# A change to a kernel

A Trainium2 kernel in raw Bass for eight cores. Each change is traced through the code before it is run; then its result is given, and at the end why.

## The inputs

From the reference program:

~~~python
kernel_name = 'mk_seq_preln_d1_jaxref_2048_fac5c6'
def setup_inputs(seed: int = 0):
    np.random.seed(seed)
    _w = jnp.asarray
    def _L0_attn_setup():
        import jax, jax.numpy as jnp
        import numpy as np
        B, S, E, H, G = (2, 2048, 2048, 16, 4)
        D = E // H
        key = jax.random.key(seed)
        ks = jax.random.split(key, 7)
        scale = 1.0 / np.sqrt(E)
        x = jax.random.normal(ks[0], (B, S, E), dtype=jnp.float32)
        Wq = jax.random.normal(ks[1], (H, E, D), dtype=jnp.float32) * scale
        bq = jax.random.normal(ks[2], (H, D), dtype=jnp.float32) * 0.02
        Wk = jax.random.normal(ks[3], (G, E, D), dtype=jnp.float32) * scale
        bk = jax.random.normal(ks[4], (G, D), dtype=jnp.float32) * 0.02
        Wv = jax.random.normal(ks[5], (G, E, D), dtype=jnp.float32) * scale
        bv = jax.random.normal(ks[6], (G, D), dtype=jnp.float32) * 0.02
        return {'x': x, 'Wq': Wq, 'bq': bq, 'Wk': Wk, 'bk': bk, 'Wv': Wv, 'bv': bv}
    _L0_attn_in = _L0_attn_setup()
    def _L0_ffn_setup():
        import jax, jax.numpy as jnp
        import numpy as np
        EPS = 1e-08
        def rms_norm(x, eps=EPS):
            mean = jnp.mean(x, axis=-1, keepdims=True)
            var = jnp.var(x, axis=-1, keepdims=True)
            return (x - mean) / jnp.sqrt(var + eps)
        def activation_quant(x):
            s = 127.0 / jnp.max(jnp.abs(x), axis=-1, keepdims=True)
            return jnp.clip(jnp.round(s * x), -128, 127) / s
        def ternary_matmul(x, w):
            return jnp.matmul(x, jnp.sign(w).T)
        key = jax.random.key(seed)
        k0, k1, k2, k3 = jax.random.split(key, 4)
        B, S, D, H = (4, 2048, 2048, 8192)
        x = jax.random.normal(k0, (B, S, D), dtype=jnp.float32)
        W_g = jax.random.normal(k1, (H, D), dtype=jnp.float32) * 0.01
        W_u = jax.random.normal(k2, (H, D), dtype=jnp.float32) * 0.01
        W_d = jax.random.normal(k3, (D, H), dtype=jnp.float32) * 0.01
        return {'x': x, 'W_g': W_g, 'W_u': W_u, 'W_d': W_d}
    _L0_ffn_in = _L0_ffn_setup()
    _d = {
        "L0_attn_x": _L0_attn_in["x"],
        "L0_attn_Wq": _L0_attn_in["Wq"],
        "L0_attn_bq": _L0_attn_in["bq"],
        "L0_attn_Wk": _L0_attn_in["Wk"],
        "L0_attn_bk": _L0_attn_in["bk"],
        "L0_attn_Wv": _L0_attn_in["Wv"],
        "L0_attn_bv": _L0_attn_in["bv"],
        "L0_ffn_W_g": _L0_ffn_in["W_g"],
        "L0_ffn_W_u": _L0_ffn_in["W_u"],
        "L0_ffn_W_d": _L0_ffn_in["W_d"],
    }
    _x0 = _d["L0_attn_x"]
    _d["L0_attn_x"] = jax.random.normal(jax.random.fold_in(jax.random.key(seed), 1), (4, 4096, 2048), dtype=_x0.dtype)
    del _x0
    return _d
~~~

## The kernel

This version passes the check below.

~~~python
import numpy as np
import ml_dtypes
import concourse.bass as bass
import concourse.mybir as mybir
from concourse.bass_utils import run_bass_kernel_spmd
F32 = mybir.dt.float32
BF16 = mybir.dt.bfloat16
AX = mybir.AxisListType.X
AF = mybir.ActivationFunctionType
ALU = mybir.AluOpType
BF16NP = ml_dtypes.bfloat16
MAGIC = float(1.5 * 2 ** 23)
EXPC = 16.0
RSQ = float(1.0 / np.sqrt(128.0))
EPS1 = 1e-5
EPS2 = 1e-8
NT = 32
NO = 16
EC = 16
H = 16
G = 4
E = 2048
HT = 64
FH = 8192
NGRP = 2
GT = NO // NGRP
TOK = GT * 128
NQ = 4
DTILE = HT // 4
PERGRP = 2 * HT + NQ * DTILE
NW = NGRP * PERGRP
NSTG = 3
NSG = 4
NETB = 6
def build_program():
    nc = bass.Bass("TRN2", target_bir_lowering=False, dynamic_dma_scratch_size=8192)
    SEM = nc.alloc_semaphore
    d_x = nc.dram_tensor("x_tiles", [NT, 128, E], F32, kind="ExternalInput").ap()
    d_wq = nc.dram_tensor("wq_in", [EC, 128, H * 128], F32, kind="ExternalInput").ap()
    d_wkv = nc.dram_tensor("wkv_in", [EC, 128, 2 * G * 128], F32, kind="ExternalInput").ap()
    d_bq = nc.dram_tensor("bqT", [128, H], F32, kind="ExternalInput").ap()
    d_bk = nc.dram_tensor("bkT", [128, G], F32, kind="ExternalInput").ap()
    d_bv = nc.dram_tensor("bv_bcast", [128, G * 128], F32, kind="ExternalInput").ap()
    d_wg = nc.dram_tensor("w_g", [HT, 128, E], F32, kind="ExternalInput").ap()
    d_wu = nc.dram_tensor("w_u", [HT, 128, E], F32, kind="ExternalInput").ap()
    d_wd = nc.dram_tensor("w_d", [NQ * DTILE, 128, E], F32, kind="ExternalInput").ap()
    d_mask = nc.dram_tensor("mask_tab", [128, 1024], BF16, kind="ExternalInput").ap()
    d_identb = nc.dram_tensor("identb", [128, 128], BF16, kind="ExternalInput").ap()
    d_cst = nc.dram_tensor("cst", [128, 8], F32, kind="ExternalInput").ap()
    d_xln = nc.dram_tensor("xln_scr", [NO, 128, E], BF16).ap()
    d_x1 = nc.dram_tensor("x1_scr", [NO, 128, E], F32).ap()
    d_xq = nc.dram_tensor("xq_scr", [NO, 128, E], BF16).ap()
    d_out = nc.dram_tensor("out", [NO, 128, E], F32, kind="ExternalOutput").ap()
    S0 = (nc.sbuf_base + 31) // 32 * 32
    at = [S0]
    def const(name, shape, dt, size):
        t = nc.alloc_sbuf_tensor_at(name, shape, dt, offset=at[0])
        at[0] += (size + 31) // 32 * 32
        return t
    identb = const("identb_sb", [128, 128], BF16, 256)
    bqT = const("bqT_sb", [128, H], F32, 64)
    bkT = const("bkT_sb", [128, G], F32, 16)
    cst = const("cst_sb", [128, 8], F32, 32)
    stats = const("stats", [128, 24], F32, 96)
    st = const("st", [128, 32], F32, 128)
    qstats = const("qstats", [128, 24], F32, 96)
    qs = const("qs", [128, 16], F32, 64)
    rden = const("rden", [128, 4], F32, 16)
    W = S0 + 1536
    K = W + 65536
    V = K + 32768
    P = V + NT * G * 129 * 2
    assert at[0] <= W and P + 88064 <= nc.sbuf_usable_end
    def SB(name, cols, dt, off):
        return nc.alloc_sbuf_tensor_at(name, [128, cols], dt, offset=off)
    Wq = SB("Wq", EC * H * 128, BF16, W)
    Kt = [SB(f"Kt{g}", NT * 128, BF16, K + 8192 * g) for g in range(G)]
    Vt = SB("Vt", NT * G * 129, BF16, V)
    Wkv = SB("Wkv", EC * 1024, BF16, P)
    xst = [SB(f"xst{i}", E, F32, P + 32768 + 8192 * i) for i in range(3)]
    xtm = [SB(f"xln_tm{i}", E, BF16, P + 57344 + 4096 * i) for i in range(2)]
    xfm = [SB(f"xln_fm{i}", 2 * E, BF16, P + 65536 + 8192 * i) for i in range(2)]
    bvb = SB("bvb", G * 128, F32, P + 81920)
    msk = SB("msk", 1024, BF16, P + 83968)
    Q = [SB(f"Q{i}", H * 128, BF16, P + 4096 * i) for i in range(2)]
    etb = [SB(f"etb{i}", 1024, BF16, P + 8192 + 2048 * i) for i in range(NETB)]
    zt = SB("zt", E, F32, P + 20480)
    xqt = SB("xq_tm", E, BF16, P + 28672)
    xr = [SB(f"xr{i}", E, F32, P + 32768 + 8192 * i) for i in range(2)]
    xqf = [SB(f"xqf{i}", E, BF16, P + 49152 + 4096 * i) for i in range(2)]
    xlo = [SB(f"xlo{i}", E, BF16, P + 57344 + 4096 * i) for i in range(2)]
    xqT = SB("xqT", GT * E, BF16, W)
    stg = [SB(f"stg{i}", E, F32, W + 32768 + 8192 * i) for i in range(NSTG)]
    sg_at = [W + 57344, W + 61440, P + 65536, P + 69632]
    sg = [SB(f"sg{i}", E, BF16, sg_at[i]) for i in range(NSG)]
    pT = SB("pT", HT * TOK, BF16, K)
    gsb = [SB(f"g_sb{i}", TOK, BF16, P + 73728 + 2048 * i) for i in range(2)]
    x1s = [SB(f"x1s{i}", 512, F32, P + 77824 + 2048 * i) for i in range(4)]
    Wkv3 = Wkv[:].rearrange("p (c n) -> p c n", c=EC)
    Wq3 = Wq[:].rearrange("p (c n) -> p c n", c=EC)
    Vt4 = Vt[:].rearrange("p (t g d) -> p t g d", t=NT, g=G)
    xqT3 = xqT[:].rearrange("p (t n) -> p t n", t=GT)
    psum0 = (nc.psum_base, nc.psum_top)
    PS = nc.alloc_psum_tensor
    xtr = [PS(f"xtr{i}", [128, E], BF16) for i in range(2)]
    kvp = [PS(f"kvp{i}", [128, 512], F32) for i in range(4)]
    nc.psum_base, nc.psum_top = psum0
    s2 = [PS(f"s2_{i}", [128, 1024], F32) for i in range(2)]
    o_ps = PS("o_ps", [128, 1024], F32)
    qb = [PS(f"qb{i}", [128, 512], F32) for i in range(2)]
    nc.psum_base, nc.psum_top = psum0
    gps, ups = [], []
    for i in range(2):
        gps.append(PS(f"g_ps{i}", [128, TOK], F32))
        ups.append(PS(f"u_ps{i}", [128, TOK], F32))
    nc.psum_base, nc.psum_top = psum0
    dps = [PS(f"d_ps{i}", [128, 512], F32) for i in range(8)]
    def o_head(h):
        c = 512 * (h // 2) + 129 * (h % 2)
        return o_ps[:, c:c + 128], o_ps[:, c:c + 129]
    den = o_ps[:].rearrange("p (b c) -> p b c", b=2)[:, :, 0:258].rearrange(
        "p b (h d) -> p b h d", d=129)[:, :, :, 128:129]
    units = []
    for j in range(NO):
        for g in range(G):
            for i, kp in enumerate([j] + list(range(j))):
                units.append((j, g, i, kp))
    NU = len(units)
    def u0(j, g):
        return 2 * j * (j + 1) + g * (j + 1)
    fill = [("q", 0, g) for g in range(G)]
    for j in range(NO):
        for g in range(G):
            if g == 2 and j >= 2:
                fill += [("x", j - 2, 0), ("x", j - 2, 1)]
            if j + 1 < NO:
                fill.append(("q", j + 1, g))
    fill += [("x", j, half) for j in (NO - 2, NO - 1) for half in range(2)]
    nth = {f: m for m, f in enumerate(fill)}
    NF = len(fill)
    def atoms(j, i):
        n = j + 1
        return [a for a, where in enumerate((0, 0, n // 3, 2 * n // 3)) if where == i]
    c_in = SEM("consts_loaded")
    ones_ok = SEM("ones_set")
    wkv_in = SEM("wkv_loaded")
    wq_in = SEM("wq_loaded")
    x_in = [SEM(f"xst{i}_loaded") for i in range(3)]
    bn_ok = SEM("bn_stats_done")
    mv_ok = SEM("mean_var_done")
    sd_ok = SEM("std_done")
    rs_ok = SEM("rstd_done")
    nm_ok = SEM("negmr_done")
    norm_ok = SEM("xln_tm_done")
    xtr_ok = SEM("xtr_done")
    fm_ok = SEM("xln_fm_done")
    kvp_ok = SEM("kv_piece_done")
    vev_ok = SEM("v_evicted")
    kev_ok = SEM("k_evicted")
    xln_out = [SEM(f"xln_fm{i}_stored") for i in range(2)]
    xlo_in = [SEM(f"xlo{i}_loaded") for i in range(2)]
    xr_in = [SEM(f"xr{i}_loaded") for i in range(2)]
    fil_ok = SEM("fill_done")
    fev_ok = SEM("fill_evicted")
    s_ok = SEM("scores_done")
    exp_ok = SEM("exp_done")
    mk_ok = SEM("masked")
    pv_ok = SEM("pv_done")
    rd_ok = SEM("rden_done")
    x1_ok = SEM("x1_done")
    x1_out = [SEM(f"xr{i}_stored") for i in range(2)]
    bn2_ok = SEM("bn2_stats_done")
    mv2_ok = SEM("mean_var2_done")
    pool_ok = SEM("pool_step_done")
    z_ok = SEM("z_done")
    am_ok = SEM("absmax_done")
    ram_ok = SEM("absmax_recip_done")
    sc_ok = SEM("quant_scales_done")
    rnd_ok = SEM("z_rounded")
    xqt_ok = SEM("xq_tm_done")
    xq_out = [SEM(f"xqf{i}_stored") for i in range(2)]
    xqT_in = SEM("xqT_loaded")
    w_in = [SEM(f"stg{i}_loaded") for i in range(NSTG)]
    sg_ok = SEM("weights_signed")
    tile_ok = SEM("weight_tile_used")
    si_ok = SEM("silu_done")
    p_ok = SEM("p_done")
    d_ok = SEM("down_bank_done")
    ev_ok = SEM("out_slice_done")
    sl_in = [SEM(f"x1s{i}_loaded") for i in range(4)]
    o_out = [SEM(f"x1s{i}_stored") for i in range(4)]
    def used(n):
        grp, i = n // PERGRP, n % PERGRP
        return (PERGRP - NQ) * grp + i + 1 - max(0, i - 2 * HT + 1) // DTILE
    def w_src(n):
        i = n % PERGRP
        if i < 2 * HT:
            return (d_wg, d_wu)[i % 2][i // 2]
        return d_wd[i - 2 * HT]
    with nc.Block() as block:
        @block.sync
        def _(y):
            for sb_t, src in ((identb, d_identb), (bqT, d_bq), (bkT, d_bk), (cst, d_cst),
                              (bvb, d_bv), (msk, d_mask)):
                y.dma_start(out=sb_t[:], in_=src).then_inc(c_in, 16)
            for t in range(3):
                y.dma_start(out=xst[t][:], in_=d_x[t]).then_inc(x_in[t], 16)
            for t in range(NT):
                if t + 3 < NT:
                    y.wait_ge(norm_ok, t + 1)
                    y.dma_start(out=xst[t % 3][:], in_=d_x[t + 3]).then_inc(x_in[t % 3], 16)
                if t % 2 == 0:
                    j = t // 2
                    y.wait_ge(fm_ok, t + 1)
                    y.dma_start(out=d_xln[j], in_=xfm[j % 2][:, 0:E]).then_inc(xln_out[j % 2], 16)
            def load_xlo(j):
                y.wait_ge(xln_out[j % 2], 16 * (j // 2 + 1))
                y.dma_start(out=xlo[j % 2][:], in_=d_xln[j]).then_inc(xlo_in[j % 2], 16)
            def load_w(n):
                if n >= NSTG:
                    y.wait_ge(sg_ok, n - NSTG + 1)
                y.dma_start(out=stg[n % NSTG][:], in_=w_src(n)).then_inc(w_in[n % NSTG], 16)
            def store_xqf(j):
                y.wait_ge(fev_ok, nth["x", j, 1] + 1)
                y.dma_start(out=d_xq[j], in_=xqf[j % 2][:]).then_inc(xq_out[j % 2], 16)
            def load_xqT(grp):
                y.wait_ge(xq_out[0], 16 * GT // 2 * (grp + 1))
                y.wait_ge(xq_out[1], 16 * GT // 2 * (grp + 1))
                y.dma_start(out=xqT3, in_=d_xq[GT * grp:GT * grp + GT].transpose([1, 0, 2])
                            ).then_inc(xqT_in, 16)
            y.wait_ge(xtr_ok, NT)
            load_xlo(0)
            load_xlo(1)
            y.wait_ge(norm_ok, NT)
            for j in range(2):
                y.dma_start(out=xr[j][:], in_=d_x[2 * j]).then_inc(xr_in[j], 16)
            for j in range(NO):
                if j + 2 < NO:
                    y.wait_ge(fil_ok, nth["q", j, 3] + 1)
                    load_xlo(j + 2)
                if j >= 2:
                    store_xqf(j - 2)
                if j == NO - 1:
                    load_w(3)
                y.wait_ge(x1_ok, G * (j + 1))
                y.dma_start(out=d_x1[j], in_=xr[j % 2][:]).then_inc(x1_out[j % 2], 16)
                if j + 2 < NO:
                    y.wait_ge(x1_out[j % 2], 16 * (j // 2 + 1))
                    y.wait_ge(z_ok, j + 1)
                    y.dma_start(out=xr[j % 2][:], in_=d_x[2 * (j + 2)]).then_inc(xr_in[j % 2], 16)
                if j == NO - 2:
                    y.wait_ge(fil_ok, nth["q", NO - 1, 3] + 1)
                    for n in range(NSTG):
                        load_w(n)
                    load_xqT(0)
            store_xqf(NO - 2)
            for n in range(4, 7):
                load_w(n)
            store_xqf(NO - 1)
            for n in range(7, NW):
                if n == 2 * HT + 8:
                    y.wait_ge(tile_ok, 2 * HT)
                    load_xqT(1)
                load_w(n)
        @block.gpsimd
        def _(gp):
            gp.memset(Vt4[:, :, :, 128:129], 1.0).then_inc(ones_ok, 1)
            for c in range(EC):
                gp.dma_start(out=Wkv3[:, c, :], in_=d_wkv[c]).then_inc(wkv_in, 16)
            for c in range(EC):
                gp.wait_ge(fm_ok, c + 2)
                gp.dma_start(out=Wq3[:, c, :], in_=d_wq[c]).then_inc(wq_in, 16)
            gp.wait_ge(c_in, 16 * 6)
            for j in range(NO):
                k = 7 * j
                gp.wait_ge(mv2_ok, j + 1)
                gp.tensor_tensor(qs[:, 2:3], qs[:, 1:2], cst[:, 1:2], ALU.add).then_inc(pool_ok, 1)
                gp.wait_ge(pool_ok, k + 1)
                gp.tensor_tensor(qs[:, 3:4], qs[:, 2:3], cst[:, 0:1], ALU.pow).then_inc(pool_ok, 1)
                gp.wait_ge(pool_ok, k + 2)
                gp.tensor_tensor(qs[:, 4:5], qs[:, 3:4], qs[:, 3:4], ALU.mult).then_inc(pool_ok, 1)
                gp.wait_ge(pool_ok, k + 3)
                gp.tensor_tensor(qs[:, 5:6], qs[:, 4:5], qs[:, 1:2], ALU.mult).then_inc(pool_ok, 1)
                gp.wait_ge(pool_ok, k + 4)
                gp.tensor_tensor(qs[:, 6:7], qs[:, 5:6], cst[:, 2:3], ALU.add).then_inc(pool_ok, 1)
                gp.wait_ge(pool_ok, k + 5)
                gp.tensor_tensor(qs[:, 7:8], qs[:, 6:7], cst[:, 0:1], ALU.pow).then_inc(pool_ok, 1)
                gp.wait_ge(pool_ok, k + 6)
                gp.tensor_tensor(qs[:, 8:9], qs[:, 3:4], qs[:, 7:8], ALU.mult).then_inc(pool_ok, 1)
            def load_slice(s):
                if s >= 4:
                    gp.wait_ge(o_out[s % 4], 16 * (s // 4))
                grp, q, t = s // 32, s // 8 % 4, s % 8
                gp.dma_start(out=x1s[s % 4][:], in_=d_x1[GT * grp + t][:, 512 * q:512 * q + 512]
                             ).then_inc(sl_in[s % 4], 16)
            def store_slice(s):
                grp, q, t = s // 32, s // 8 % 4, s % 8
                gp.wait_ge(ev_ok, s + 1)
                gp.dma_start(out=d_out[GT * grp + t][:, 512 * q:512 * q + 512], in_=x1s[s % 4][:]
                             ).then_inc(o_out[s % 4], 16)
            gp.wait_ge(x1_out[0], 16 * NO // 2)
            gp.wait_ge(x1_out[1], 16 * NO // 2)
            gp.wait_ge(mk_ok, G * NO)
            NS = NGRP * NQ * 8
            for s in range(4):
                load_slice(s)
            for b in range(0, NS, 4):
                for s in range(b, b + 4):
                    store_slice(s)
                if b + 4 < NS:
                    for s in range(b + 4, b + 8):
                        load_slice(s)
            for i in range(4):
                gp.wait_ge(o_out[i], 16 * NS // 4)
        @block.vector
        def _(v):
            def bn(t):
                v.wait_ge(x_in[t % 3], 16 * (t // 3 + 1))
                for c in range(4):
                    i = v.bn_stats(stats[:, 6 * c:6 * c + 6], xst[t % 3][:, 512 * c:512 * c + 512])
                i.then_inc(bn_ok, 1)
                v.wait_ge(bn_ok, t + 1)
                v.bn_aggr(st[:, 8 * (t % 4):8 * (t % 4) + 2], stats[:]).then_inc(mv_ok, 1)
            def rstd(t):
                b = 8 * (t % 4)
                v.wait_ge(sd_ok, t + 1)
                v.reciprocal(st[:, b + 3:b + 4], st[:, b + 2:b + 3]).then_inc(rs_ok, 1)
                v.wait_ge(rs_ok, t + 1)
                v.tensor_scalar(st[:, b + 4:b + 5], st[:, b:b + 1], st[:, b + 3:b + 4], -1.0,
                                ALU.mult, ALU.mult).then_inc(nm_ok, 1)
            def fm(t):
                v.wait_ge(xtr_ok, t + 1)
                if t >= 4:
                    v.wait_ge(kvp_ok, 6 * (t // 2 - 1))
                    if t % 2 == 0:
                        v.wait_ge(xln_out[t // 2 % 2], 16 * (t // 4))
                v.tensor_copy(xfm[t // 2 % 2][:, E * (t % 2):E * (t % 2) + E], xtr[t % 2][:]
                              ).then_inc(fm_ok, 1)
            def vev(t):
                idx = 6 * (t // 2) + t % 2
                v.wait_ge(kvp_ok, idx + 1)
                v.tensor_tensor(Vt4[:, t, :, 0:128],
                                kvp[idx % 4][:].rearrange("p (g d) -> p g d", g=G),
                                bvb[:].rearrange("p (g d) -> p g d", g=G), ALU.add
                                ).then_inc(vev_ok, 1)
            for j in range(-2, NT // 2):
                for h in range(2):
                    if j >= 0:
                        if j == 0 and h == 0:
                            v.wait_ge(c_in, 16 * 6)
                            v.wait_ge(ones_ok, 1)
                        vev(2 * j + h)
                    if 2 * j + 4 + h < NT:
                        bn(2 * j + 4 + h)
                    if 0 <= 2 * j + 2 + h < NT:
                        fm(2 * j + 2 + h)
                    if 2 * j + 4 + h < NT:
                        rstd(2 * j + 4 + h)
            def q_evict(j, g):
                m = nth["q", j, g]
                v.wait_ge(fil_ok, m + 1)
                v.tensor_tensor(Q[j % 2][:, 512 * g:512 * g + 512].rearrange("p (h q) -> p h q", h=4),
                                qb[m % 2][:].rearrange("p (h q) -> p h q", h=4),
                                bqT[:, 4 * g:4 * g + 4].unsqueeze(2).broadcast_to([128, 4, 128]),
                                ALU.add).then_inc(fev_ok, 1)
            def xq_evict(j):
                for half in range(2):
                    m = nth["x", j, half]
                    v.wait_ge(fil_ok, m + 1)
                    if j >= 2 and half == 0:
                        v.wait_ge(xq_out[j % 2], 16 * (j // 2))
                    v.tensor_copy(xqf[j % 2][:, 1024 * half:1024 * half + 1024],
                                  qb[m % 2][:].bitcast(BF16)).then_inc(fev_ok, 1)
            def mask(j, g):
                v.wait_ge(exp_ok, u0(j, g) + 1)
                e = etb[u0(j, g) % NETB]
                v.tensor_tensor(e[:], e[:], msk[:], ALU.mult).then_inc(mk_ok, 1)
            def x1(j, g):
                v.wait_ge(pv_ok, u0(j, g) + j + 1)
                v.reciprocal(rden[:].rearrange("p (b h d) -> p b h d", b=2, d=1), den).then_inc(rd_ok, 1)
                v.wait_ge(rd_ok, G * j + g + 1)
                if g == 0:
                    v.wait_ge(xr_in[j % 2], 16 * (j // 2 + 1))
                for h in range(4):
                    cs = slice(512 * g + 128 * h, 512 * g + 128 * h + 128)
                    i = v.scalar_tensor_tensor(xr[j % 2][:, cs], o_head(h)[0], rden[:, h:h + 1],
                                               xr[j % 2][:, cs], ALU.mult, ALU.add)
                i.then_inc(x1_ok, 1)
            def quant(j, piece):
                x = xr[j % 2]
                if piece == 0:
                    v.wait_ge(x1_ok, G * (j + 1))
                    for c in range(4):
                        i = v.bn_stats(qstats[:, 6 * c:6 * c + 6], x[:, 512 * c:512 * c + 512])
                    i.then_inc(bn2_ok, 1)
                    v.wait_ge(bn2_ok, j + 1)
                    v.bn_aggr(qs[:, 0:2], qstats[:]).then_inc(mv2_ok, 1)
                elif piece == 1:
                    v.wait_ge(pool_ok, 7 * (j + 1))
                    v.tensor_scalar(zt[:], x[:], qs[:, 0:1], qs[:, 8:9],
                                    ALU.subtract, ALU.mult).then_inc(z_ok, 1)
                elif piece == 2:
                    v.wait_ge(z_ok, j + 1)
                    v.reduce_max(qs[:, 9:10], zt[:], axis=AX,
                                 apply_absolute_value=True).then_inc(am_ok, 1)
                    v.wait_ge(am_ok, j + 1)
                    v.reciprocal(qs[:, 10:11], qs[:, 9:10]).then_inc(ram_ok, 1)
                    v.tensor_scalar(qs[:, 12:13], qs[:, 9:10], float(1.0 / 127.0), None, ALU.mult)
                    v.wait_ge(ram_ok, j + 1)
                    v.tensor_scalar(qs[:, 11:12], qs[:, 10:11], 127.0, None,
                                    ALU.mult).then_inc(sc_ok, 1)
                else:
                    v.wait_ge(sc_ok, j + 1)
                    v.tensor_scalar(zt[:], zt[:], qs[:, 11:12], MAGIC,
                                    ALU.mult, ALU.add).then_inc(rnd_ok, 1)
                    v.wait_ge(rnd_ok, j + 1)
                    if j >= 1:
                        v.wait_ge(fil_ok, nth["x", j - 1, 1] + 1)
                    v.tensor_scalar(xqt[:], zt[:], MAGIC, qs[:, 12:13],
                                    ALU.subtract, ALU.mult).then_inc(xqt_ok, 1)
            for g in range(G):
                q_evict(0, g)
            for j in range(NO):
                for g in range(G):
                    mask(j, g)
                    if j >= 1:
                        quant(j - 1, g)
                    if g == 2 and j >= 2:
                        xq_evict(j - 2)
                    if j + 1 < NO:
                        q_evict(j + 1, g)
                    x1(j, g)
            xq_evict(NO - 2)
            for piece in range(4):
                quant(NO - 1, piece)
            xq_evict(NO - 1)
            for grp in range(NGRP):
                for ht in range(HT):
                    k, n = HT * grp + ht, PERGRP * grp + 2 * ht
                    v.wait_ge(tile_ok, used(n + 1))
                    v.wait_ge(si_ok, k + 1)
                    if k == 32:
                        for i in range(2):
                            v.wait_ge(x1_out[i], 16 * NO // 2)
                            v.wait_ge(xq_out[i], 16 * NO // 2)
                    v.tensor_tensor(pT[:, TOK * ht:TOK * ht + TOK], ups[ht % 2][:], gsb[ht % 2][:],
                                    ALU.mult).then_inc(p_ok, 1)
                for s in range(32 * grp, 32 * grp + 32):
                    v.wait_ge(d_ok, s + 1)
                    v.wait_ge(sl_in[s % 4], 16 * (s // 4 + 1))
                    v.tensor_tensor(x1s[s % 4][:], dps[s % 8][:], x1s[s % 4][:],
                                    ALU.add).then_inc(ev_ok, 1)
        @block.scalar
        def _(s):
            def norm(t):
                b = 8 * (t % 4)
                s.wait_ge(mv_ok, t + 1)
                s.activation(st[:, b + 2:b + 3], st[:, b + 1:b + 2], AF.Sqrt,
                             bias=cst[:, 1:2]).then_inc(sd_ok, 1)
                s.wait_ge(nm_ok, t + 1)
                if t >= 2:
                    s.wait_ge(xtr_ok, t - 1)
                s.activation(xtm[t % 2][:], xst[t % 3][:], AF.Identity, bias=st[:, b + 4:b + 5],
                             scale=st[:, b + 3:b + 4]).then_inc(norm_ok, 1)
            def kev(j, g):
                idx = 6 * j + 2 + g
                s.wait_ge(kvp_ok, idx + 1)
                s.activation(Kt[g][:, 256 * j:256 * j + 256], kvp[idx % 4][:, 0:256], AF.Identity,
                             bias=bkT[:, g:g + 1]).then_inc(kev_ok, 1)
            def sign(n):
                s.wait_ge(w_in[n % NSTG], 16 * (n // NSTG + 1))
                if n >= NSG:
                    grp, i = (n - NSG) // PERGRP, (n - NSG) % PERGRP - 2 * HT
                    if i >= 0 and i % DTILE == DTILE - 1:
                        s.wait_ge(d_ok, 32 * grp + 8 * (i // DTILE + 1))
                    else:
                        s.wait_ge(tile_ok, used(n - NSG))
                s.activation(sg[n % NSG][:], stg[n % NSTG][:], AF.Sign).then_inc(sg_ok, 1)
            s.wait_ge(c_in, 16 * 6)
            for j in range(-2, NT // 2):
                if 2 * j + 4 < NT:
                    norm(2 * j + 4)
                if j >= 0:
                    kev(j, 0)
                if 2 * j + 5 < NT:
                    norm(2 * j + 5)
                if j >= 0:
                    for g in range(1, G):
                        kev(j, g)
            for u, (j, g, i, kp) in enumerate(units):
                s.wait_ge(s_ok, u + 1)
                if u >= NETB:
                    s.wait_ge(pv_ok, u - NETB + 1)
                s.activation(etb[u % NETB][:], s2[u % 2][:], AF.Exp, bias=-EXPC,
                             scale=RSQ).then_inc(exp_ok, 1)
                if j == NO - 1 and i == j and g >= 1:
                    sign(g - 1)
            sign(3)
            for grp in range(NGRP):
                for ht in range(HT):
                    k, n = HT * grp + ht, PERGRP * grp + 2 * ht
                    s.wait_ge(tile_ok, used(n))
                    if k >= 2:
                        s.wait_ge(p_ok, k - 1)
                    s.activation(gsb[ht % 2][:], gps[ht % 2][:], AF.Silu).then_inc(si_ok, 1)
                    sign(n + NSG)
                    sign(n + NSG + 1)
                for n in range(PERGRP * grp + 2 * HT + NSG, min(NW, PERGRP * (grp + 1) + NSG)):
                    sign(n)
        @block.tensor
        def _(te):
            def tr(t):
                te.wait_ge(norm_ok, t + 1)
                if t >= 2:
                    te.wait_ge(fm_ok, t - 1)
                for c in range(EC):
                    i = te.transpose(xtr[t % 2][:, 128 * c:128 * c + 128],
                                     xtm[t % 2][:, 128 * c:128 * c + 128], identb[:])
                i.then_inc(xtr_ok, 1)
            def piece_free(idx):
                if idx >= 4:
                    j, i = (idx - 4) // 6, (idx - 4) % 6
                    if i < 2:
                        te.wait_ge(vev_ok, 2 * j + i + 1)
                    else:
                        te.wait_ge(kev_ok, 4 * j + i - 1)
            def v_piece(t):
                idx = 6 * (t // 2) + t % 2
                te.wait_ge(fm_ok, t + 1)
                piece_free(idx)
                for c in range(EC):
                    o = E * (t % 2) + 128 * c
                    i = te.matmul(kvp[idx % 4][:], xfm[t // 2 % 2][:, o:o + 128],
                                  Wkv3[:, c, 512:1024], start=(c == 0), stop=(c == EC - 1))
                i.then_inc(kvp_ok, 1)
            def k_piece(j, g):
                idx = 6 * j + 2 + g
                piece_free(idx)
                x2 = xfm[j % 2][:].rearrange("p (t n) -> p t n", t=2)
                for c in range(EC):
                    i = te.matmul(kvp[idx % 4][:, 0:256].rearrange("p (t n) -> p t n", t=2),
                                  Wkv3[:, c, 128 * g:128 * g + 128], x2[:, :, 128 * c:128 * c + 128],
                                  start=(c == 0), stop=(c == EC - 1))
                i.then_inc(kvp_ok, 1)
            te.wait_ge(c_in, 16 * 6)
            tr(0)
            tr(1)
            te.wait_ge(wkv_in, 16 * EC)
            for j in range(NT // 2):
                v_piece(2 * j)
                if 2 * j + 2 < NT:
                    tr(2 * j + 2)
                v_piece(2 * j + 1)
                k_piece(j, 0)
                if 2 * j + 3 < NT:
                    tr(2 * j + 3)
                for g in range(1, G):
                    k_piece(j, g)
            def bank_free(m):
                if m >= 2:
                    te.wait_ge(fev_ok, m - 1)
            def q_atom(j, g, a):
                m = nth["q", j, g]
                if a == 0:
                    bank_free(m)
                    te.wait_ge(xlo_in[j % 2], 16 * (j // 2 + 1))
                h = 4 * g + a
                for c in range(EC):
                    i = te.matmul(qb[m % 2][:, 128 * a:128 * a + 128], Wq3[:, c, 128 * h:128 * h + 128],
                                  xlo[j % 2][:, 128 * c:128 * c + 128],
                                  start=(c == 0), stop=(c == EC - 1))
                if a == 3:
                    i.then_inc(fil_ok, 1)
            def xq_tr(j):
                te.wait_ge(xqt_ok, j + 1)
                for half in range(2):
                    m = nth["x", j, half]
                    bank_free(m)
                    ps = qb[m % 2][:].bitcast(BF16)
                    for c in range(8):
                        cc = 8 * half + c
                        i = te.transpose(ps[:, 128 * c:128 * c + 128],
                                         xqt[:, 128 * cc:128 * cc + 128], identb[:])
                    i.then_inc(fil_ok, 1)
            def qk(u):
                j, g, i, kp = units[u]
                if i == 0:
                    te.wait_ge(fev_ok, nth["q", j, g] + 1)
                if u >= 2:
                    te.wait_ge(exp_ok, u - 1)
                for half in range(2):
                    kt = 2 * kp + half
                    ins = te.matmul(s2[u % 2][:, 512 * half:512 * half + 512],
                                    Kt[g][:, 128 * kt:128 * kt + 128],
                                    Q[j % 2][:, 512 * g:512 * g + 512], start=True, stop=True)
                ins.then_inc(s_ok, 1)
            def pv(u):
                j, g, i, kp = units[u]
                te.wait_ge(exp_ok, u + 1)
                if i == 0:
                    n = G * j + g
                    te.wait_ge(mk_ok, n + 1)
                    if n >= 1:
                        te.wait_ge(x1_ok, n)
                for half in range(2):
                    kt = 2 * kp + half
                    for h in range(4):
                        ins = te.matmul(o_head(h)[1],
                                        etb[u % NETB][:, 512 * half + 128 * h:512 * half + 128 * h + 128],
                                        Vt4[:, kt, g, :],
                                        start=(i == 0 and half == 0 and h % 2 == 0),
                                        stop=(i == j and half == 1 and h % 2 == 1))
                ins.then_inc(pv_ok, 1)
            te.wait_ge(vev_ok, NT)
            te.wait_ge(kev_ok, G * NT // 2)
            te.wait_ge(wq_in, 16 * EC)
            te.wait_ge(ones_ok, 1)
            for g in range(G):
                for a in range(4):
                    q_atom(0, g, a)
            qk(0)
            qk(1)
            for u, (j, g, i, kp) in enumerate(units):
                if i == 0 and g == 2 and j >= 2:
                    xq_tr(j - 2)
                if j + 1 < NO:
                    for a in atoms(j, i):
                        q_atom(j + 1, g, a)
                pv(u)
                if u + 2 < NU:
                    qk(u + 2)
            xq_tr(NO - 2)
            def w_tile(n):
                te.wait_ge(sg_ok, n + 1)
                return sg[n % NSG]
            for grp in range(NGRP):
                te.wait_ge(xqT_in, 16 * (grp + 1))
                for ht in range(HT):
                    k = HT * grp + ht
                    if k == 1:
                        xq_tr(NO - 1)
                    for which, ps in enumerate((gps[ht % 2], ups[ht % 2])):
                        n = PERGRP * grp + 2 * ht + which
                        w = w_tile(n)
                        if ht >= 2:
                            te.wait_ge((si_ok, p_ok)[which], k - 1)
                        elif grp == 1:
                            te.wait_ge(ev_ok, 32 * grp - 6 + 4 * ht + 2 * which)
                        elif ht == 1 and which == 0:
                            te.wait_ge(x1_ok, G * NO)
                        elif ht == 1:
                            te.wait_ge(fev_ok, NF)
                        for hf in range(2):
                            for c in range(EC):
                                i = te.matmul(
                                    ps[:, 512 * hf:512 * hf + 512].rearrange("p (t n) -> p t n", t=4),
                                    w[:, 128 * c:128 * c + 128],
                                    xqT3[:, 4 * hf:4 * hf + 4, 128 * c:128 * c + 128],
                                    start=(c == 0), stop=(c == EC - 1))
                        i.then_inc(tile_ok, 1)
                for q in range(NQ):
                    for it in range(DTILE):
                        n = PERGRP * grp + 2 * HT + DTILE * q + it
                        w = w_tile(n)
                        if q == 0:
                            te.wait_ge(p_ok, HT * grp + min(HT, 4 * it + 4))
                        for t in range(8):
                            if it == 0 and q == 0:
                                te.wait_ge((si_ok, p_ok)[t // 2 % 2], HT * grp + HT - 1 + t // 4)
                            elif it == 0:
                                te.wait_ge(ev_ok, 32 * grp + 8 * (q - 1) + t + 1)
                            for cc in range(4):
                                hc = 4 * it + cc
                                i = te.matmul(dps[t][:], pT[:, TOK * hc + 128 * t:TOK * hc + 128 * t + 128],
                                              w[:, 512 * cc:512 * cc + 512],
                                              start=(it == 0 and cc == 0),
                                              stop=(it == DTILE - 1 and cc == 3))
                            if it == DTILE - 1:
                                i.then_inc(d_ok, 1)
                        if it < DTILE - 1:
                            i.then_inc(tile_ok, 1)
    return nc
def _prep_inputs(x_b, par, shared):
    m = dict(shared)
    x = x_b.reshape(NO, 2, 128, E)
    m["x_tiles"] = np.ascontiguousarray(x[:, ::-1] if par else x).reshape(NT, 128, E)
    tab = np.zeros((128, 2, 4, 128), dtype=BF16NP)
    tri = (np.arange(128)[:, None] <= np.arange(128)[None, :]).astype(BF16NP)
    tab[:, 0] = tri[:, None, :]
    tab[:, 1] = float(par)
    m["mask_tab"] = np.ascontiguousarray(tab.reshape(128, 1024))
    return m
def _shared(Wq, bq, Wk, bk, Wv, bv, Wg, Wu, Wd):
    m = {}
    m["wq_in"] = np.ascontiguousarray(
        Wq.reshape(H, EC, 128, 128).transpose(1, 2, 0, 3).reshape(EC, 128, H * 128))
    wkv = np.concatenate([Wk, Wv], axis=0)
    m["wkv_in"] = np.ascontiguousarray(
        wkv.reshape(2 * G, EC, 128, 128).transpose(1, 2, 0, 3).reshape(EC, 128, 2 * G * 128))
    m["bqT"] = np.ascontiguousarray(bq.T)
    m["bkT"] = np.ascontiguousarray(bk.T)
    m["bv_bcast"] = np.ascontiguousarray(np.broadcast_to(bv.reshape(1, G * 128), (128, G * 128)))
    for name, w in (("w_g", Wg), ("w_u", Wu)):
        m[name] = np.ascontiguousarray(
            w.reshape(HT, 128, EC, 128).transpose(0, 3, 2, 1).reshape(HT, 128, E))
    m["w_d"] = np.ascontiguousarray(
        Wd.reshape(NQ, 512, DTILE, 4, 128).transpose(0, 2, 4, 3, 1).reshape(NQ * DTILE, 128, E))
    m["identb"] = np.eye(128, dtype=BF16NP)
    cc = np.zeros((128, 8), dtype=np.float32)
    cc[:, 0] = -0.5
    cc[:, 1] = EPS1
    cc[:, 2] = EPS2
    m["cst"] = cc
    return m
def kernel(L0_attn_x, L0_attn_Wq, L0_attn_bq, L0_attn_Wk, L0_attn_bk,
           L0_attn_Wv, L0_attn_bv, L0_ffn_W_g, L0_ffn_W_u, L0_ffn_W_d):
    x = np.asarray(L0_attn_x, dtype=np.float32)
    B, S, _ = x.shape
    nc = build_program()
    shared = _shared(*[np.asarray(a, np.float32) for a in
                       (L0_attn_Wq, L0_attn_bq, L0_attn_Wk, L0_attn_bk, L0_attn_Wv, L0_attn_bv,
                        L0_ffn_W_g, L0_ffn_W_u, L0_ffn_W_d)])
    in_maps = [_prep_inputs(x[c // 2], c % 2, shared) for c in range(8)]
    res = run_bass_kernel_spmd(nc, in_maps, core_ids=list(range(8)))
    out = np.empty((B, S, E), dtype=np.float32)
    for c in range(8):
        b, par = c // 2, c % 2
        out[b].reshape(NT, 128, E)[par::2] = np.asarray(res.results[c]["out"]).reshape(NO, 128, E)
    return out
~~~

## The check

Each version is built for the chip and then run in the instruction-level simulator with its race detector on. The run must end, and the outputs must be finite and agree with the reference within bounds. A version can fail by a data race, a semaphore race, a deadlock, NaN or inf, wrong values, a read of memory that it has not written, or a refusal by the build. The simulator fills memory that was never written with NaN and refuses most reads of bytes that still belong to an earlier tile.

## Change 1, to the kernel above

~~~diff
--- before.py
+++ after.py
@@ -138,12 +138,17 @@
     fill += [("x", j, half) for j in (NO - 2, NO - 1) for half in range(2)]
     nth = {f: m for m, f in enumerate(fill)}
     NF = len(fill)
+    pieces = [("v", t, 0) for t in range(4)] + [("k", j, g) for j in range(2) for g in range(G)]
+    for j in range(2, NT // 2):
+        pieces += [("v", 2 * j, 0), ("v", 2 * j + 1, 0)] + [("k", j, g) for g in range(G)]
+    pidx = {p: m for m, p in enumerate(pieces)}
     def atoms(j, i):
         n = j + 1
         return [a for a, where in enumerate((0, 0, n // 3, 2 * n // 3)) if where == i]
     c_in = SEM("consts_loaded")
     ones_ok = SEM("ones_set")
-    wkv_in = SEM("wkv_loaded")
+    wv_in = [SEM(f"wv{i}_loaded") for i in range(4)]
+    wk_in = SEM("wk_loaded")
     wq_in = SEM("wq_loaded")
     x_in = [SEM(f"xst{i}_loaded") for i in range(3)]
     bn_ok = SEM("bn_stats_done")
@@ -200,10 +205,11 @@
     with nc.Block() as block:
         @block.sync
         def _(y):
+            y.dma_start(out=xst[0][:], in_=d_x[0]).then_inc(x_in[0], 16)
             for sb_t, src in ((identb, d_identb), (bqT, d_bq), (bkT, d_bk), (cst, d_cst),
                               (bvb, d_bv), (msk, d_mask)):
                 y.dma_start(out=sb_t[:], in_=src).then_inc(c_in, 16)
-            for t in range(3):
+            for t in range(1, 3):
                 y.dma_start(out=xst[t][:], in_=d_x[t]).then_inc(x_in[t], 16)
             for t in range(NT):
                 if t + 3 < NT:
@@ -264,11 +270,16 @@
                 load_w(n)
         @block.gpsimd
         def _(gp):
+            wkv = d_wkv.rearrange("c p n -> p c n")
+            for i in range(4):
+                gp.dma_start(out=Wkv3[:, 4 * i:4 * i + 4, 512:1024],
+                             in_=wkv[:, 4 * i:4 * i + 4, 512:1024]).then_inc(wv_in[i], 16)
+            for i in range(4):
+                gp.dma_start(out=Wkv3[:, 4 * i:4 * i + 4, 0:512],
+                             in_=wkv[:, 4 * i:4 * i + 4, 0:512]).then_inc(wk_in, 16)
             gp.memset(Vt4[:, :, :, 128:129], 1.0).then_inc(ones_ok, 1)
             for c in range(EC):
-                gp.dma_start(out=Wkv3[:, c, :], in_=d_wkv[c]).then_inc(wkv_in, 16)
-            for c in range(EC):
-                gp.wait_ge(fm_ok, c + 2)
+                gp.wait_ge(fm_ok, 4 + 3 * c // 2)
                 gp.dma_start(out=Wq3[:, c, :], in_=d_wq[c]).then_inc(wq_in, 16)
             gp.wait_ge(c_in, 16 * 6)
             for j in range(NO):
@@ -331,13 +342,13 @@
             def fm(t):
                 v.wait_ge(xtr_ok, t + 1)
                 if t >= 4:
-                    v.wait_ge(kvp_ok, 6 * (t // 2 - 1))
+                    v.wait_ge(kvp_ok, pidx["k", t // 2 - 2, G - 1] + 1)
                     if t % 2 == 0:
                         v.wait_ge(xln_out[t // 2 % 2], 16 * (t // 4))
                 v.tensor_copy(xfm[t // 2 % 2][:, E * (t % 2):E * (t % 2) + E], xtr[t % 2][:]
                               ).then_inc(fm_ok, 1)
             def vev(t):
-                idx = 6 * (t // 2) + t % 2
+                idx = pidx["v", t, 0]
                 v.wait_ge(kvp_ok, idx + 1)
                 v.tensor_tensor(Vt4[:, t, :, 0:128],
                                 kvp[idx % 4][:].rearrange("p (g d) -> p g d", g=G),
@@ -349,7 +360,11 @@
                         if j == 0 and h == 0:
                             v.wait_ge(c_in, 16 * 6)
                             v.wait_ge(ones_ok, 1)
-                        vev(2 * j + h)
+                        if j != 1:
+                            vev(2 * j + h)
+                        elif h == 0:
+                            vev(2)
+                            vev(3)
                     if 2 * j + 4 + h < NT:
                         bn(2 * j + 4 + h)
                     if 0 <= 2 * j + 2 + h < NT:
@@ -463,7 +478,7 @@
                 s.activation(xtm[t % 2][:], xst[t % 3][:], AF.Identity, bias=st[:, b + 4:b + 5],
                              scale=st[:, b + 3:b + 4]).then_inc(norm_ok, 1)
             def kev(j, g):
-                idx = 6 * j + 2 + g
+                idx = pidx["k", j, g]
                 s.wait_ge(kvp_ok, idx + 1)
                 s.activation(Kt[g][:, 256 * j:256 * j + 256], kvp[idx % 4][:, 0:256], AF.Identity,
                              bias=bkT[:, g:g + 1]).then_inc(kev_ok, 1)
@@ -519,22 +534,24 @@
                 i.then_inc(xtr_ok, 1)
             def piece_free(idx):
                 if idx >= 4:
-                    j, i = (idx - 4) // 6, (idx - 4) % 6
-                    if i < 2:
-                        te.wait_ge(vev_ok, 2 * j + i + 1)
+                    kind, t, g = pieces[idx - 4]
+                    if kind == "v":
+                        te.wait_ge(vev_ok, t + 1)
                     else:
-                        te.wait_ge(kev_ok, 4 * j + i - 1)
+                        te.wait_ge(kev_ok, G * t + g + 1)
             def v_piece(t):
-                idx = 6 * (t // 2) + t % 2
+                idx = pidx["v", t, 0]
                 te.wait_ge(fm_ok, t + 1)
                 piece_free(idx)
                 for c in range(EC):
+                    if t == 0 and c % 4 == 0:
+                        te.wait_ge(wv_in[c // 4], 16)
                     o = E * (t % 2) + 128 * c
                     i = te.matmul(kvp[idx % 4][:], xfm[t // 2 % 2][:, o:o + 128],
                                   Wkv3[:, c, 512:1024], start=(c == 0), stop=(c == EC - 1))
                 i.then_inc(kvp_ok, 1)
             def k_piece(j, g):
-                idx = 6 * j + 2 + g
+                idx = pidx["k", j, g]
                 piece_free(idx)
                 x2 = xfm[j % 2][:].rearrange("p (t n) -> p t n", t=2)
                 for c in range(EC):
@@ -545,8 +562,19 @@
             te.wait_ge(c_in, 16 * 6)
             tr(0)
             tr(1)
-            te.wait_ge(wkv_in, 16 * EC)
-            for j in range(NT // 2):
+            v_piece(0)
+            v_piece(1)
+            tr(2)
+            v_piece(2)
+            tr(3)
+            v_piece(3)
+            te.wait_ge(wk_in, 16 * 4)
+            for j in range(2):
+                for g in range(G):
+                    k_piece(j, g)
+                    if j == 0 and g % 2:
+                        tr(4 + g // 2)
+            for j in range(2, NT // 2):
                 v_piece(2 * j)
                 if 2 * j + 2 < NT:
                     tr(2 * j + 2)
~~~

### Trace

1. Hunks in order.
- `pieces`/`pidx`: a table of K/V piece order for PSUM slots `kvp[idx % 4]`.
- Semaphores: `wkv_in` becomes `wv_in[0..3]` and `wk_in`, four more in all.
- sync: `xst[0]` is loaded ahead of the constants.
- gpsimd: 16 Wkv DMAs become 8 (V columns 512:1024, then K columns 0:512). The memset moves after them, and the Wq waits become `4 + 3 * c // 2`.
- vector: `fm` waits on a `pidx` count, `vev` takes its index from `pidx`, and vev(2), vev(3) run together at j = 1.
- scalar: `kev` takes its index from `pidx`.
- tensor: `piece_free` uses the table, `v_piece(0)` waits per chunk, and there is a new prologue for j = 0, 1.

2. Table numbers. v0..v3 have indices 0..3, k(0,g) has 4+g, and k(1,g) has 8+g. From j = 2 the base is 12 + 6(j-2) = 6j, so v is 6j, 6j+1 and k is 6j+2+g, the old formula. The last is k(15,3) = 95. The total of 96 is unchanged.

3. Does tensor issue pieces in table order, as the `kvp_ok` counts require? It issues v0, v1, tr2, v2, tr3, v3, then k(0,0), k(0,1), tr4, k(0,2), k(0,3), tr5, k(1,0..3), then v4, tr6, v5, k(2,0), tr7 and so on. This matches. Transposes: 0 and 1 first, then 2, 3, 4, 5 (`tr(4 + g // 2)` for g = 1, 3), then 6..31 from the loop, each once and in order. The Trainium skill states that matmuls complete in program order, so count n names piece n-1.

4. PSUM slot reuse. `kind, t, g = pieces[idx - 4]`. k(0,0) at 4 needs vev_ok 1; k(0,3) at 7 needs vev_ok 4. k(1,0) at 8 needs kev_ok 1; k(1,3) needs kev_ok 4. v4 at 12 follows k(1,0), so kev_ok 4*1+0+1 = 5. v5 needs 6, k(2,0) needs 7, k(2,1) needs 8. k(2,2) at 16 follows v4: vev_ok 5. Vector evicts V in order of t and scalar evicts K in (j,g) order, so the counts name the right evictions. Each `kvp` is one 2 KiB bank, and distinct slots are distinct banks.

5. Overwriting `xfm`. v0, v1 and k(0,*) read xfm[0]; fm(4) and fm(5) wait for pidx k(0,3) + 1 = 8, after all of them. fm(6) waits for 12, after k(1,3), the last reader of xfm[1]. fm(8) waits for 18, the same as before. The store of the lower half is covered by `xln_out[...]` at 16*(t//4). Closed.

6. Reads of `xfm`: v1 waits fm_ok 2, v2 waits 3, v3 waits 4. k(0,g) and k(1,g) come after v3, so tiles 0..3 are written. From j = 2, v_piece(2j+1) precedes k(j,*). The early K pieces see complete tiles.

7. Can the new prologue deadlock? Vector runs bn0, rstd0, bn1, rstd1, bn2, fm0, rstd2, bn3, fm1, rstd3, vev0, bn4, fm2, rstd4, vev1, bn5, fm3, rstd5, vev2, vev3, bn6, fm4, rstd6, bn7, fm5, rstd7, vev4.
- fm2 needs tr2, which needs norm2 and fm_ok 1 after v1 (fm_ok 2): both available. fm3 needs tr3, after v2 (fm_ok 3): available.
- rstd5 needs sd_ok 6 from norm(5), which stands behind kev(0,0), needing kvp_ok 5. k(0,0) needs v3 (fm_ok 4) and vev_ok 1, both earlier on vector. norm(5) then needs xtr_ok 4: done.
- vev2 and vev3 need kvp_ok 3 and 4: done.
- fm4 needs xtr_ok 5 and kvp_ok 8. tr4 needs norm_ok 5 and fm_ok 3; k(0,2) and k(0,3) need vev_ok 3 and 4, issued just before. That is why the two evictions stand ahead of fm4; they are there.
- tr5 needs norm_ok 6 and fm_ok 4: met.

8. Next part of the chain. rstd6 needs norm(6), after kev(0,1..3): pieces up to 8 exist. bn6 precedes fm4, so mv_ok 7 exists. bn7 needs load 7: sync at t = 4 waits norm_ok 5 and has passed fm_ok 3. fm5 needs xtr_ok 6. rstd7 needs norm(7), after kev(1,0), which needs kvp_ok 9; k(1,0) needs only kev_ok 1. norm(7) needs xtr_ok 6. v4 then needs kev_ok 5 and fm_ok 5. v5 needs kev(1,1), after norm(7), whose rstd7 precedes vev4. bn8 needs load 8: norm_ok 6 and fm_ok 5. tr6 needs norm_ok 7 and fm_ok 5. fm6 needs kvp_ok 12 and the second store. No cycle; from here order and numbers equal the old ones, through j = 15.

9. Transposition buffers: tr(t) still waits fm_ok t-1, and norm(t) still waits xtr_ok t-1. `stats` between bn6 and bn7: rstd6 waits sd_ok 7, which follows mv_ok 7, so bn_aggr is finished. No reuse hazard is added.

10. Weights. Chunk i covers c = 4i..4i+3; `v_piece(0)` waits `wv_in[c // 4]` at 16 before c = 0, 4, 8, 12. One DMA increments each semaphore, so 16 means landed. Later V pieces follow on tensor. `wk_in` waits 64, the sum of all four DMAs, so no partial mix can meet it. V columns 512:1024 and K columns 0:512 cover everything read. The wait inside an accumulation group is harmless: no other matmul is issued to that bank between.

11. DMA legality. Source `[p, c, n]` has shape [128, 4, 512], as does the destination, with partitions in dim 0. The fp32 to bf16 cast is on gpsimd, where the Trainium skill allows casting. Runs are 512 elements, so about 512 data descriptors per side per DMA, 32 per engine. The descriptor scratch is 8192 bytes per partition; 16 partitions hold 8192 descriptors of 16 bytes, against 4096 a side for all eight DMAs. Enough.

12. gpsimd order: the memset touches only Vt column 128, while vev writes 0:128; `ones_ok` is waited by vector and tensor. Wq waits run from 4 to 4 + 45//2 = 26, at most 32; fm does not depend on Wq. W has no earlier user. Sync: x_in[0] still gets one first load, and c_in still totals 96.

13. Names: no `wkv_in` use remains among the changed lines (its issue and its wait are both removed). About 67 semaphores, below the 256 on the core, of which some are reserved.

14. Forecast: no fault is found. The riskiest access is fm4 overwriting xfm[0] with K pieces postponed; `v.wait_ge(kvp_ok, pidx["k", t // 2 - 2, G - 1] + 1)` closes it, and vev(2), vev(3) ahead of it close the deadlock. A pass is expected.

Verdict before the run: it passes the check (chance of passing: 91 in 100).

### Result

The version passed the check. It also gave the right result on a Trainium2 chip.

## Why change 1 passed

A near version failed with a data race:

~~~text
PsumBankConflict: PSUM bank conflict (core 0): DVE READ(xtr0) and the earlier PE WRITE(xtr0) both use PSUM bank 0, partitions 0-31, and nothing orders them: the earlier instruction is PE instruction #344 and engine DVE is only synchronized with PE instructions through #336.
Prior Instruction I-7722 :  PE Matmult out=[dt.bfloat16@xtr0_set+896:[[2048, 128], [1, 128]]] in=[dt.bfloat16@identb_sb_43_set:[[128, 128], [1, 128]], dt.bfloat16@xln_tm0_62_set+896:[[2048, 128], [1, 128]]] start_tensor_calc=True stop_tensor_calc=True is_transpose=True tile_size=(128, 128) tile_position=(0, 0) 
[cut]
~~~

From that version to this one:

~~~diff
--- before.py
+++ after.py
@@ -573,6 +573,6 @@
                 for g in range(G):
                     k_piece(j, g)
-                    if g % 2:
-                        tr(2 * j + 4 + g // 2)
+                    if j == 0 and g % 2:
+                        tr(4 + g // 2)
             for j in range(2, NT // 2):
                 v_piece(2 * j)
~~~

The change moves `tr(4)` and `tr(5)` out of the main loop and in among the K pieces of j = 0. It breaks most easily if a tile is transposed twice. The line that prevents this is `if j == 0 and g % 2: tr(4 + g // 2)`; the loop from j = 2 then continues with `tr(2 * j + 2)` and `tr(2 * j + 3)`, at j = 2 tiles 6 and 7. Each tile is transposed once, so `fm`'s `xtr_ok` wait of t + 1 names its own transpose, and `fm_ok` of t - 1 protects the buffer.

The near version also ran `tr(6)` and `tr(7)` at j = 1, and the j = 2 loop repeated them. The message fits by count. Matmuls and transposes up to the end of `v_piece(4)` make 336, which is what `vev(4)`'s wait proves to DVE. The repeated `tr(6)` is 337 to 352; its eighth chunk, c = 7, is #344, column 896 of `xtr0`, read from `xln_tm0`. The next DVE read of `xtr0` after `vev(4)` is `fm(6)`, whose wait is satisfied by `xtr_ok` 7 from the first `tr(6)`. The repeat waits only for `fm_ok` 5, so nothing orders it with `fm(6)`. The deciding rule is from the skill page: two engines on one PSUM bank and quadrant must be ordered by a semaphore, and the message applies it.

The trace in hindsight. The forecast was right. Step 3 decided it: it lists the transposes as 0..3, then 4 and 5, then 6..31, "each once and in order", which is exactly what the near version breaks. Step 9 adds the two waits that guard `xtr` and `xtm`. Recounting the piece indices (v at 6j, 6j+1 from j = 2, last 95), the slot waits, the 67 semaphores, the Wq maximum of 26 and the 4096 descriptors gives the trace's numbers. The result settles, for the simulator and for this chip run, the deadlock walk of steps 7 and 8 and the descriptor space of step 11.

To carry over. When loop iterations are peeled into a prologue, list every index that the prologue and the remaining loop issue: a repeated producer adds semaphore counts and rewrites a buffer that its consumer's wait no longer covers.
